# Gated multi-head cross-attention over a layer-normalized context, with residual

A Trainium2 kernel in Tile, and a series of changes to it. Each change is traced through the code, then its result is given.

The kernel handles 32 batches of 112 queries and 375 keys with 16 heads; a prologue scales and transposes the four weights into high and low halves, and a main loop then overlaps the stages of several batches. VectorE normalizes each context in place, TensorE computes the projections, scores and weighted sums in PSUM, ScalarE evaluates the exponentials, and GpSimd forms some of the low halves. Scores come from stacked F16 rows in `kst` and `qst`, where row 96 carries the mask and rows 97 and 98 subtract the row maximum. Most steps enter a heap with a position, and `drain` emits the steps in position order; the framework derives the waits from the reads and writes in that emission order. Several buffers are reused: the natural-layout weights overlay `qst_all`, `kst_all`, `vct_all` and `at_all` during the prologue, and tiles of one tag share the slots of their pool.

## The reference

~~~python
import numpy as np
import jax
import jax.numpy as jnp
def _softmax(x, axis=-1):
    return jax.nn.softmax(x, axis=axis)
def _gelu(x):
    return jax.nn.gelu(x, approximate=True)
def _silu(x):
    return jax.nn.silu(x)
def _sigmoid(x):
    return jax.nn.sigmoid(x)
def _layernorm(x, axis=-1, eps=1e-05):
    m = jnp.mean(x, axis=axis, keepdims=True)
    v = jnp.var(x, axis=axis, keepdims=True)
    return (x - m) / jnp.sqrt(v + eps)
def _scatter_add(tgt, idx, src, axis=0):
    return tgt.at[idx].add(src)
def _segment_sum(src, seg, n):
    return jax.ops.segment_sum(src, seg, n)
kernel_name = 'mk_xattn_seq_d1_seqx_r4_bc1146'
def setup_inputs(seed: int=0):
    np.random.seed(seed)
    _w = jnp.asarray
    def _rec_inputs():
        import jax
        import jax.numpy as jnp
        _rk = jax.random.key(seed)
        x = -0.0003929 + 0.9999 * jax.random.normal(jax.random.fold_in(_rk, 1), (32, 112, 512), jnp.float32)
        _lenS = 112 - jax.random.randint(jax.random.fold_in(_rk, 7), (32,), 0, max(1, 112 // 4) + 1, jnp.int32)
        _lenS2 = 375 - jax.random.randint(jax.random.fold_in(_rk, 8), (32,), 0, max(1, 375 // 4) + 1, jnp.int32)
        _ctx_2048P = jax.random.normal(jax.random.fold_in(_rk, 11), (32, 16, 512), jnp.float32)
        _ctx_2048c = jax.random.dirichlet(jax.random.fold_in(_rk, 511), 0.3 * jnp.ones((16,), jnp.float32), (32, 375))
        _ctx_2048t = jnp.einsum('bsk,bkd->bsd', _ctx_2048c, _ctx_2048P)
        _ctx_2048t = _ctx_2048t * jax.lax.rsqrt(jnp.mean(jnp.square(_ctx_2048t)) + 1e-12) * 0.953939
        ctx_2048 = -8.57375e-05 + 0.999917 * (_ctx_2048t + 0.3 * jax.random.normal(jax.random.fold_in(_rk, 611), (32, 375, 512), jnp.float32))
        _validS = jnp.arange(112)[None, :] < _lenS[:, None]
        _validS2 = jnp.arange(375)[None, :] < _lenS2[:, None]
        _causal = jnp.tril(jnp.ones((112, 112), dtype=bool))
        mask_BxS2_bf1 = jnp.ones((32, 375), dtype=bool)
        return (x, ctx_2048, mask_BxS2_bf1)
    x, ctx_2048, mask_BxS2_bf1 = _rec_inputs()
    def _L0_xattn_setup():
        import jax, jax.numpy as jnp
        import numpy as np
        HIDDEN = 512
        HEADS = 16
        HEAD_DIM = HIDDEN // HEADS
        LN_EPS = 1e-05
        GATE_INIT = 0.5
        def _layer_norm(x, gamma, beta):
            mu = jnp.mean(x, axis=-1, keepdims=True)
            var = jnp.mean(jnp.square(x - mu), axis=-1, keepdims=True)
            return (x - mu) * jax.lax.rsqrt(var + LN_EPS) * gamma + beta
        key = jax.random.key(seed)
        ks = jax.random.split(key, 8)
        B, T_TEXT, T_AUDIO = (4, 512, 375)
        s = 0.02
        return {'hidden_states': jax.random.normal(ks[0], (B, T_TEXT, HIDDEN), jnp.float32), 'audio_kv': jax.random.normal(ks[1], (B, T_AUDIO, HIDDEN), jnp.float32), 'audio_attention_mask': jnp.ones((B, T_AUDIO), dtype=bool), 'Wq': jax.random.normal(ks[2], (HIDDEN, HIDDEN), jnp.float32) * s, 'Wk': jax.random.normal(ks[3], (HIDDEN, HIDDEN), jnp.float32) * s, 'Wv': jax.random.normal(ks[4], (HIDDEN, HIDDEN), jnp.float32) * s, 'Wo': jax.random.normal(ks[5], (HIDDEN, HIDDEN), jnp.float32) * s, 'ln_gamma': jnp.ones((HIDDEN,), jnp.float32), 'ln_beta': jnp.zeros((HIDDEN,), jnp.float32), 'gate': jnp.array([GATE_INIT], jnp.float32)}
    _L0_xattn_all = _L0_xattn_setup()
    _L0_xattn_in = {k: v for k, v in _L0_xattn_all.items() if k in ('Wq', 'Wk', 'Wv', 'Wo', 'ln_gamma', 'ln_beta', 'gate')}
    del _L0_xattn_all
    return {'x': x, 'ctx_2048': ctx_2048, 'mask_BxS2_bf1': mask_BxS2_bf1, 'L0_xattn_Wq': _L0_xattn_in['Wq'], 'L0_xattn_Wk': _L0_xattn_in['Wk'], 'L0_xattn_Wv': _L0_xattn_in['Wv'], 'L0_xattn_Wo': _L0_xattn_in['Wo'], 'L0_xattn_ln_gamma': _L0_xattn_in['ln_gamma'], 'L0_xattn_ln_beta': _L0_xattn_in['ln_beta'], 'L0_xattn_gate': _L0_xattn_in['gate']}
def reference(x, ctx_2048, mask_BxS2_bf1, L0_xattn_Wq, L0_xattn_Wk, L0_xattn_Wv, L0_xattn_Wo, L0_xattn_ln_gamma, L0_xattn_ln_beta, L0_xattn_gate):
    import jax
    import jax.numpy as jnp
    def _L0_xattn_ref(hidden_states, audio_kv, audio_attention_mask, Wq, Wk, Wv, Wo, ln_gamma, ln_beta, gate):
        import jax, jax.numpy as jnp
        import numpy as np
        HIDDEN = 512
        HEADS = 16
        HEAD_DIM = HIDDEN // HEADS
        LN_EPS = 1e-05
        GATE_INIT = 0.5
        def _layer_norm(x, gamma, beta):
            mu = jnp.mean(x, axis=-1, keepdims=True)
            var = jnp.mean(jnp.square(x - mu), axis=-1, keepdims=True)
            return (x - mu) * jax.lax.rsqrt(var + LN_EPS) * gamma + beta
        B, Tt, D = hidden_states.shape
        Ta = audio_kv.shape[1]
        scale = HEAD_DIM ** (-0.5)
        a = _layer_norm(audio_kv, ln_gamma, ln_beta)
        Q = (hidden_states @ Wq.T).reshape(B, Tt, HEADS, HEAD_DIM).transpose(0, 2, 1, 3)
        K = (a @ Wk.T).reshape(B, Ta, HEADS, HEAD_DIM).transpose(0, 2, 1, 3)
        V = (a @ Wv.T).reshape(B, Ta, HEADS, HEAD_DIM).transpose(0, 2, 1, 3)
        scores = jnp.einsum('bhtd,bhsd->bhts', Q, K) * scale
        mask = audio_attention_mask[:, None, None, :]
        scores = jnp.where(mask, scores, jnp.float32(-jnp.inf))
        attn = jax.nn.softmax(scores, axis=-1)
        out = jnp.einsum('bhts,bhsd->bhtd', attn, V)
        out = out.transpose(0, 2, 1, 3).reshape(B, Tt, D)
        out = out @ Wo.T
        return hidden_states + jnp.tanh(gate) * out
    x = _L0_xattn_ref(x, ctx_2048, mask_BxS2_bf1, L0_xattn_Wq, L0_xattn_Wk, L0_xattn_Wv, L0_xattn_Wo, L0_xattn_ln_gamma, L0_xattn_ln_beta, L0_xattn_gate)
    return x
_drawn_inputs = setup_inputs
def setup_inputs(seed=0):
    import zlib
    import numpy as np
    out = dict(_drawn_inputs(seed))
    spreads = {'L0_xattn_ln_gamma': (1.0, 0.6), 'L0_xattn_ln_beta': (0.0, 0.8)}
    factors = {'L0_xattn_Wq': 8.0, 'L0_xattn_Wk': 8.0}
    for name, (base, spread) in spreads.items():
        noise = np.random.default_rng([zlib.crc32(name.encode()), seed]).standard_normal(out[name].shape)
        drawn = base * np.exp(spread * noise) if base else spread * noise
        out[name] = jnp.asarray(drawn.astype(out[name].dtype))
    for name, factor in factors.items():
        out[name] = (out[name] * factor).astype(out[name].dtype)
    return out
~~~

## The kernel

This version passes the check below.

~~~python
import heapq
import math
from contextlib import ExitStack
import concourse.bass as bass
import concourse.tile as tile
from concourse import mybir
from concourse.masks import make_identity
from concourse._compat import with_exitstack
F32 = mybir.dt.float32
F32R = mybir.dt.float32r
F16 = mybir.dt.float16
U32 = mybir.dt.uint32
AF = mybir.ActivationFunctionType
ALU = mybir.AluOpType
AX = mybir.AxisListType
PSUM = bass.MemoryType.PSUM
G = 4
H = 16
HD = 32
KT = 4
NC3 = 3
CP = 125
NAT = 9
CW = CP
NS = NC3 * CW
KP = NS + 3
VP = 2 * HD + 2
BIG = 32768.0
EXP_MASK = 0x7F800000
LOG_TOP = 12.0 * math.log(2.0)
EPS = 1e-5
SQRT_D = math.sqrt(512.0)
@with_exitstack
def xattn_kernel(
    ctx: ExitStack,
    tc: tile.TileContext,
    x: bass.AP,
    cx: bass.AP,
    mask: bass.AP,
    wq: bass.AP,
    wk: bass.AP,
    wv: bass.AP,
    wo: bass.AP,
    gamma: bass.AP,
    beta: bass.AP,
    gate: bass.AP,
    out: bass.AP,
):
    nc = tc.nc
    B, NQ, D = x.shape
    NG = B // G
    GQ = G * NQ
    AW = GQ + 16
    keep = ctx.enter_context(tc.tile_pool(name="keep", bufs=1))
    ps_pj = ctx.enter_context(tc.tile_pool(name="ps_pj", bufs=3, space=PSUM))
    ps_qk = ctx.enter_context(tc.tile_pool(name="ps_qk", bufs=2, space=PSUM))
    ps_mx = ctx.enter_context(tc.tile_pool(name="ps_mx", bufs=2, space=PSUM))
    ps_av = ctx.enter_context(tc.tile_pool(name="ps_av", bufs=1, space=PSUM))
    def kt(shape, dt, name):
        return keep.tile(shape, dt, name=name, tag=name)
    seq = [0]
    queue = []
    clock = [0.0]
    def put(pos, fn, *a):
        seq[0] += 1
        heapq.heappush(queue, (pos, seq[0], fn, a))
    def later(delay, fn, *a):
        put(clock[0] + delay, fn, *a)
    def drain():
        while queue:
            pos, _, fn, a = heapq.heappop(queue)
            clock[0] = pos
            fn(*a)
    def nm(s):
        seq[0] += 1
        return f"{s}_{seq[0]}"
    def bank():
        return ps_pj.tile([128, 512], F32, name=nm("pj"), tag="pj")
    ident = kt([128, 128], F32, "ident")
    wT = {}
    for w in "kvqo":
        dt = F16 if w in "kv" else F32R
        wT[w] = (kt([128, KT, D], dt, f"w{w}h"), kt([128, KT, D], dt, f"w{w}l"))
    bk = kt([128, KT], F32, "bk")
    bv = kt([128, KT], F32, "bv")
    qmx = kt([128, 1], F32, "qmx")
    tg = kt([128, 1], F32, "tg")
    mbias = kt([128, NC3, B], F32, "mbias")
    mrow = kt([B, KP], F16, "mrow")
    kst_all = kt([128, 2, H, KP], F16, "kst")
    qst_all = kt([128, 3, H, NQ], F16, "qst")
    vct_all = kt([128, 2, NC3, H, VP], F16, "vct")
    at_all = kt([128, 2, NAT, AW], F16, "at")
    kst = [kst_all[:, i] for i in range(2)]
    qst = [qst_all[:, i] for i in range(3)]
    vct = [vct_all[:, i] for i in range(2)]
    ath = [at_all[:, 0, i] for i in range(NAT)]
    atl = [at_all[:, 1, i] for i in range(NAT)]
    xh = tuple(kt([128, NC3 * D], F16, f"xh{i}") for i in range(2))
    aT_all = kt([128, 2, 2, NC3, KT, 128], F16, "aT")
    aT = [[aT_all[:, b, i] for i in range(2)] for b in range(2)]
    khi = kt([128, KT, KP], F16, "khi")
    klo = kt([128, KT, KP], F16, "klo")
    x_pool = ctx.enter_context(tc.tile_pool(name="x_pool", bufs=1))
    cx_pool = ctx.enter_context(tc.tile_pool(name="cx_pool", bufs=2))
    def load_ctx(b):
        t = cx_pool.tile([128, NC3, D], F32, name=nm("cx"), tag="cx")
        src = cx[b].rearrange("(p c) f -> p c f", c=NC3)
        nc.sync.dma_start(out=t[0:112], in_=src[0:112])
        nc.sync.dma_start(out=t[112:CP], in_=src[112:CP])
        return t
    st = {}
    def load_next(b):
        st["cx", b] = load_ctx(b)
    w_pool = ctx.enter_context(tc.tile_pool(name="w_pool", bufs=2))
    xt_pool = ctx.enter_context(tc.tile_pool(name="xt_pool", bufs=1))
    q_pool = ctx.enter_context(tc.tile_pool(name="q_pool", bufs=2))
    mhalf = kt([128, NC3], F32, "mhalf")
    half = kt([128, KT], F32, "half")
    def ln(b, gap=1.2, lag=2.0, lo_eng=None):
        lo_eng = lo_eng or nc.gpsimd
        t = st["cx", b]
        s6 = w_pool.tile([128, NC3, 6], F32, name=nm("s6"), tag="s6")
        mv = w_pool.tile([128, NC3, 2], F32, name=nm("mv"), tag="mv")
        rs = w_pool.tile([128, NC3], F32, name=nm("rs"), tag="rs")
        ve = w_pool.tile([128, NC3], F32, name=nm("ve"), tag="ve")
        def stats(c):
            ins = nc.vector.bn_stats(out=s6[:CP, c], in_=t[:CP, c])
            if b in (1, 2):
                tc.keep_in_program_order(ins)
            nc.vector.bn_aggr(out=mv[:CP, c], in_=s6[:CP, c])
        def rstd():
            nc.gpsimd.tensor_scalar(out=ve[:CP], in0=mv[:CP, :, 1], scalar1=EPS, scalar2=None, op0=ALU.add)
            nc.gpsimd.tensor_tensor(rs[:CP], ve[:CP], mhalf[:CP], op=ALU.pow)
        def norm(c):
            nc.vector.tensor_scalar(
                out=t[:CP, c],
                in0=t[:CP, c],
                scalar1=mv[:CP, c, 0:1],
                scalar2=rs[:CP, c : c + 1],
                op0=ALU.subtract,
                op1=ALU.mult,
            )
        def hi(c):
            nc.vector.tensor_copy(xh[0][:CP, D * c : D * c + D], t[:CP, c])
        def lo(c):
            lo_eng.tensor_tensor(
                xh[1][:CP, D * c : D * c + D], t[:CP, c], xh[0][:CP, D * c : D * c + D], op=ALU.subtract
            )
        def turn_over(i):
            nc.sync.dma_start(
                out=aT[b % 2][i].rearrange("p c k s -> p (c k) s"), in_=xh[i], transpose=True
            )
        for c in range(NC3):
            later(gap * c, stats, c)
            later(gap * (c + 3) + lag, norm, c)
            later(gap * (c + 3) + lag + 0.1, hi, c)
            later(gap * (c + 3) + lag + 0.2, lo, c)
        later(gap * 2 + 0.1, rstd)
        later(gap * 6 + lag, turn_over, 0)
        later(gap * 6 + lag + 1.0, turn_over, 1)
    def split3(p, lhs, rhs, data_left=True):
        pairs = ((0, 0), (0, 1), (1, 0)) if data_left else ((0, 0), (1, 0), (0, 1))
        fns = []
        for i, (a, b) in enumerate(pairs):
            for k in range(KT):
                first, last = i == 0 and k == 0, i == 2 and k == KT - 1
                fns.append((lhs(a, k), rhs(b, k), first, last))
        for l, r, f, s in fns:
            nc.tensor.matmul(p, l, r, start=f, stop=s)
    def k_proj(b, m):
        p = bank()
        a = aT[b % 2]
        split3(
            p[:, :NS].rearrange("p (c s) -> p c s", c=NC3),
            lambda i, k: wT["k"][i][:, k, 128 * m : 128 * m + 128],
            lambda i, k: a[i][:, :, k, 0:CP],
            data_left=False,
        )
        pv, hi, lo, bi = p[:, :NS], khi[:, m, 0:NS], klo[:, m, 0:NS], bk[:, m : m + 1]
        later(2.0, lambda: nc.scalar.activation(hi, pv, AF.Identity, bias=bi))
        later(
            2.8,
            lambda: nc.vector.scalar_tensor_tensor(
                out=lo, in0=pv, scalar=bi, in1=hi, op0=ALU.add, op1=ALU.subtract
            ),
        )
    def q_load(g):
        t = x_pool.tile([128, G, D], F32, name=nm("x"), tag="x")
        nc.sync.dma_start(out=t[:NQ], in_=x[G * g : G * g + G].rearrange("b q f -> q b f"))
        st["x", g] = t
    def over(t, off, n=KT):
        d = "a b c d"[: 2 * len(t.shape) - 3]
        f = t.rearrange(f"p {d} -> p ({d})")
        return f[:, off : off + 2 * n * D].bitcast(F32).rearrange("p (m i) -> p m i", m=n)
    nat = {
        "k": over(qst_all, 0),
        "q": over(kst_all, H * KP),
        "v": over(vct_all, 2 * NC3 * H * VP - 2 * KT * D),
        "o": over(at_all, 0),
    }
    def load_perm(t, w):
        for j in range(4):
            nc.sync.dma_start(
                out=t[32 * j : 32 * j + 32],
                in_=w[128 * j : 128 * j + 128].rearrange("(m d) i -> d m i", d=HD),
            )
    def load_nat(t, w):
        nc.sync.dma_start(out=t, in_=w.rearrange("(m p) i -> p m i", p=128))
    def spread_max(dst, col):
        p = ps_av.tile([128, 512], F32, name=nm("sp"), tag="av")
        n = col.shape[0]
        nc.tensor.matmul(p[:, :n], col.broadcast_to([n, 128]), ident[:n, :n], start=True, stop=True)
        later(0.5, lambda: nc.vector.tensor_reduce(out=dst, in_=p[:, :n], axis=AX.X, op=ALU.max))
    def pow2(dst, src):
        nc.vector.tensor_scalar(
            out=dst.bitcast(U32), in0=src.bitcast(U32), scalar1=EXP_MASK, scalar2=None, op0=ALU.bitwise_and
        )
    def k_stack(b, j):
        t = kst[b % 2]
        if j == 0:
            nc.sync.dma_start(out=t[96:97], in_=mrow[b : b + 1].unsqueeze(1).broadcast_to([1, H, KP]))
        for r, s in ((0, khi), (64, khi), (32, klo)):
            nc.sync.dma_start(out=t[r : r + 32, 4 * j : 4 * j + 4], in_=s[32 * j : 32 * j + 32])
    def v_proj(b, c):
        p = bank()
        a = aT[b % 2]
        split3(
            p,
            lambda i, k: a[i][:, c, k],
            lambda i, k: wT["v"][i][:, k],
        )
        v = vct[b % 2]
        pv = p[:CP].rearrange("p (h d) -> p h d", h=H)
        hi, lo = v[:CP, c, :, 0:HD], v[:CP, c, :, HD + 1 : VP - 1]
        later(2.7, lambda: nc.scalar.copy(hi, pv))
        later(3.5, lambda: nc.vector.tensor_tensor(lo, pv, hi, op=ALU.subtract))
    def q_scale(g, lag=2.5):
        t = st["x", g]
        ax = w_pool.tile([128, G + 1], F32, name=nm("ax"), tag="ax")
        d = q_pool.tile([128, 1], F32, name=nm("d"), tag="d")
        sc = q_pool.tile([128, 1], F32, name=nm("sc"), tag="sc", bufs=3)
        def top(i):
            nc.vector.tensor_reduce(
                out=ax[:NQ, i : i + 1], in_=t[:NQ, i], axis=AX.X, op=ALU.max, apply_absolute_value=True
            )
        def tops():
            nc.vector.tensor_reduce(out=ax[:NQ, G : G + 1], in_=ax[:NQ, 0:G], axis=AX.X, op=ALU.max)
            spread_max(d, ax[:NQ, G : G + 1])
        def fin():
            nc.vector.tensor_scalar(out=d, in0=d, scalar1=qmx, scalar2=1e-30, op0=ALU.mult, op1=ALU.max)
            pow2(sc, d)
            nc.vector.tensor_scalar(out=d, in0=sc, scalar1=1.0 / 1024.0, scalar2=None, op0=ALU.mult)
            nc.vector.reciprocal(d, d)
            nc.vector.tensor_scalar(
                out=sc, in0=sc, scalar1=1.0 / (1024.0 * math.sqrt(HD)), scalar2=None, op0=ALU.mult
            )
        for i in range(G):
            later(0.6 * i, top, i)
        later(lag, tops)
        later(lag + 0.9, fin)
        st["d", g] = d
        st["sc", g] = sc
        st["xT", g] = tuple(xt_pool.tile([128, KT, GQ], F32R, name=nm("xT"), tag=f"xT{i}") for i in range(2))
        st["q", g] = tuple(q_pool.tile([128, G, KT, NQ], F16, name=nm("q"), tag=f"q{i}") for i in range(2))
    def q_trans(g, k):
        t = st["x", g]
        hi, lo = st["xT", g]
        p = bank()
        for i in range(G):
            nc.tensor.transpose(
                p[:, NQ * i : NQ * i + NQ], t[:NQ, i, 128 * k : 128 * k + 128], ident[:NQ, :NQ]
            )
        later(0.5, lambda: nc.scalar.copy(hi[:, k], p[:, :GQ]))
        later(1.3, lambda: nc.vector.tensor_tensor(lo[:, k], p[:, :GQ], hi[:, k], op=ALU.subtract))
    def q_proj(g, m):
        p = bank()
        xT = st["xT", g]
        split3(
            p[:, :GQ],
            lambda i, k: wT["q"][i][:, k, 128 * m : 128 * m + 128],
            lambda i, k: xT[i][:, k],
            data_left=False,
        )
        hi, lo = st["q", g]
        d = st["d", g]
        pv = p[:, :GQ].rearrange("p (b q) -> p b q", b=G)
        later(2.4, lambda: nc.scalar.activation(hi[:, :, m], pv, AF.Copy, scale=d))
        later(
            3.2,
            lambda: nc.vector.scalar_tensor_tensor(
                out=lo[:, :, m], in0=pv, scalar=d, in1=hi[:, :, m], op0=ALU.mult, op1=ALU.subtract
            ),
        )
    def q_stack(b):
        g, i = divmod(b, G)
        hi, lo = st["q", g]
        t = qst[b % 3]
        for r, s in ((0, hi), (32, hi), (64, lo)):
            for j in range(4):
                nc.sync.dma_start(out=t[r : r + 32, 4 * j : 4 * j + 4], in_=s[32 * j : 32 * j + 32, i])
    def max_head(b, h):
        if h == 0:
            st["M", b] = w_pool.tile([128, H], F32, name=nm("M"), tag="M")
        p = ps_mx.tile([128, 512], F32, name=nm("mx"), tag="mx")
        nc.tensor.matmul(p[:NQ, :NS], qst[b % 3][:97, h], kst[b % 2][:97, h, 0:NS], start=True, stop=True)
        m = st["M", b][:NQ, h : h + 1]
        later(0.3, lambda: nc.vector.tensor_reduce(out=m, in_=p[:NQ, :NS], axis=AX.X, op=ALU.max))
    def max_rows(b):
        p = bank()
        nc.tensor.transpose(p[:H, :NQ], st["M", b][:NQ], ident[:NQ, :NQ])
        mm = w_pool.tile([H, 2, NQ], F16, name=nm("mm"), tag="mm")
        t = qst[b % 3]
        def rows():
            nc.vector.tensor_scalar(out=mm[:, 0], in0=p[:H, :NQ], scalar1=-1.0 / BIG, scalar2=None, op0=ALU.mult)
            nc.vector.scalar_tensor_tensor(
                out=mm[:, 1], in0=mm[:, 0], scalar=-BIG, in1=p[:H, :NQ], op0=ALU.mult, op1=ALU.subtract
            )
            for r in range(2):
                nc.sync.dma_start(out=t[97 + r : 98 + r], in_=mm[:, r])
        later(0.3, rows)
    def at_slot(b, g, c):
        return (3 * (4 * b + g) + c) % NAT
    def qk(b, g, c):
        p = ps_qk.tile([128, 512], F32, name=nm("qk"), tag="qk")
        k, q = kst[b % 2], qst[b % 3]
        for i in range(4):
            h = 4 * g + i
            nc.tensor.matmul(
                p[:, NQ * i : NQ * i + NQ], k[:99, h, CW * c : CW * c + 128], q[:99, h], start=True, stop=True
            )
        s = at_slot(b, g, c)
        e = e_pool.tile([128, D], F32, name=nm("e"), tag="e")
        sc = st["sc", b // G][:CP]
        bi = mbias[:CP, c, b : b + 1]
        hi, lo = ath[s][:CP, :GQ], atl[s][:CP, :GQ]
        later(0.3, lambda: nc.scalar.activation(e[:CP, :GQ], p[:CP, :GQ], AF.Exp, bias=bi, scale=sc))
        later(0.9, lambda: nc.scalar.copy(hi, e[:CP, :GQ]))
        later(1.7, lambda: nc.gpsimd.tensor_tensor(lo, e[:CP, :GQ], hi, op=ALU.subtract))
    def av(b, g):
        if g == 0:
            st["o", b] = o_pool.tile([128, H, HD], F32, name=nm("o"), tag="o")
        p = ps_av.tile([128, 512], F32, name=nm("av"), tag="av")
        p = p[:, : 4 * VP].rearrange("p (i v) -> p i v", i=4)
        v = vct[b % 2]
        for i in range(4):
            h = 4 * g + i
            for c in range(NC3):
                s = at_slot(b, g, c)
                nc.tensor.matmul(
                    p[:, i, 0 : VP - 1], ath[s][:CP, NQ * i : NQ * i + 128], v[:CP, c, h, 0 : VP - 1],
                    start=c == 0, stop=False, skip_group_check=True,
                )
            for c in range(NC3):
                s = at_slot(b, g, c)
                nc.tensor.matmul(
                    p[:, i, 0 : HD + 1], atl[s][:CP, NQ * i : NQ * i + 128], v[:CP, c, h, 0 : HD + 1],
                    start=False, stop=c == 2, skip_group_check=True,
                )
        t = w_pool.tile([128, 4, HD], F32, name=nm("t"), tag="t")
        u = w_pool.tile([128, 4, HD], F32, name=nm("u"), tag="u", bufs=1)
        r = w_pool.tile([128, 4, 1], F32, name=nm("r"), tag="r")
        o = st["o", b][:NQ, 4 * g : 4 * g + 4]
        def evac():
            nc.vector.reciprocal(r[:NQ], p[:NQ, :, HD : HD + 1])
            nc.vector.tensor_tensor(u[:NQ], p[:NQ, :, 0:HD], t[:NQ], op=ALU.add)
            nc.vector.tensor_tensor(o, u[:NQ], r[:NQ].broadcast_to([NQ, 4, HD]), op=ALU.mult)
        later(0.8, lambda: nc.scalar.copy(t[:NQ], p[:NQ, :, HD + 1 : VP - 1]))
        later(1.3, evac)
    def o_trans(b):
        xf = w_pool.tile([128, D], F32, name=nm("xf"), tag="xf")
        nc.sync.dma_start(out=xf[:NQ], in_=x[b])
        st["xf", b] = xf
        p = bank()
        o = st["o", b].rearrange("p h d -> p (h d)")
        for k in range(KT):
            nc.tensor.transpose(p[:, NQ * k : NQ * k + NQ], o[:NQ, 128 * k : 128 * k + 128], ident[:NQ, :NQ])
        oT = tuple(o_pool.tile([128, KT, NQ], F32R, name=nm("oT"), tag=f"oT{i}") for i in range(2))
        st["oT", b] = oT
        def his():
            for k in range(KT):
                nc.scalar.activation(oT[0][:, k], p[:, NQ * k : NQ * k + NQ], AF.Identity, bias=bv[:, k : k + 1])
        def los():
            for k in range(KT):
                nc.vector.scalar_tensor_tensor(
                    out=oT[1][:, k],
                    in0=p[:, NQ * k : NQ * k + NQ],
                    scalar=bv[:, k : k + 1],
                    in1=oT[0][:, k],
                    op0=ALU.add,
                    op1=ALU.subtract,
                )
        later(0.5, his)
        later(1.6, los)
    def o_proj(b):
        p = bank()
        oT = st["oT", b]
        split3(p[:NQ], lambda i, k: oT[i][:, k], lambda i, k: wT["o"][i][:, k])
        xf = st["xf", b]
        def fin():
            nc.vector.scalar_tensor_tensor(
                out=xf[:NQ], in0=p[:NQ], scalar=tg[:NQ], in1=xf[:NQ], op0=ALU.mult, op1=ALU.add
            )
            nc.sync.dma_start(out=out[b], in_=xf[:NQ])
        later(2.8, fin)
    e_pool = ctx.enter_context(tc.tile_pool(name="e_pool", bufs=3))
    with tc.tile_pool(name="prep", bufs=1) as prep:
        bb = over(at_all, 2 * KT * D, 1)[:, 0]
        g4 = prep.tile([2 * KT, 128], F32, name="g4")
        gT = prep.tile([128, 2 * KT], F32, name="gT")
        gmx = prep.tile([128, 1], F32, name="gmx")
        mk = prep.tile([B, CP * NC3], mybir.dt.uint8, name="mk")
        mf = prep.tile([B, NC3, CW], F32, name="mf")
        gt = prep.tile([128, 1], F32, name="gt")
        rbig = prep.tile([1, KP], F16, name="rbig")
        rone = prep.tile([1, KP], F16, name="rone")
        def small(name, n=KT):
            return prep.tile([128, n], F32, name=name)
        ss = {w: small(f"ss_{w}") for w in "kqv"}
        rn = {w: small(f"rn_{w}") for w in "kqv"}
        up = {w: small(f"up_{w}") for w in "kv"}
        dn = {w: small(f"dn_{w}") for w in "kv"}
        gm = small("gm", 1)
        bm = small("bm", 1)
        ones = small("ones", 1)
        sb = small("sb")
        bias = {"k": bk, "v": bv}
        def norm_a(w, m, sq):
            nc.scalar.activation(sq, nat[w][:, m], AF.Square, accum_out=ss[w][:, m : m + 1])
        def norm_v(w, m, sq):
            nc.vector.scalar_tensor_tensor(
                out=sq, in0=nat[w][:, m], scalar=1.0, in1=nat[w][:, m], op0=ALU.mult, op1=ALU.mult,
                accum_out=ss[w][:, m : m + 1],
            )
        def norms(w):
            nc.gpsimd.tensor_scalar(out=ss[w], in0=ss[w], scalar1=1e-30, scalar2=None, op0=ALU.max)
            nc.gpsimd.tensor_tensor(rn[w], ss[w], half, op=ALU.pow)
        def dot(w, m):
            t = e_pool.tile([128, D], F32, name=nm("dot"), tag="e")
            nc.gpsimd.tensor_tensor(t, nat[w][:, m], bb, op=ALU.mult)
            later(4.0, lambda: nc.scalar.activation(t, t, AF.Copy, accum_out=bias[w][:, m : m + 1]))
        def dot_v(w, m):
            nc.vector.scalar_tensor_tensor(
                out=sq[1], in0=nat[w][:, m], scalar=1.0, in1=bb, op0=ALU.mult, op1=ALU.mult,
                accum_out=bias[w][:, m : m + 1],
            )
        def factors(w):
            nc.vector.tensor_scalar(out=rn[w], in0=rn[w], scalar1=gmx, scalar2=1e-30, op0=ALU.mult, op1=ALU.max)
            pow2(dn[w], rn[w])
            nc.vector.tensor_scalar(out=dn[w], in0=dn[w], scalar1=1.0 / 1024.0, scalar2=None, op0=ALU.mult)
            nc.vector.reciprocal(up[w], dn[w])
        def scale_v(w, m, by):
            nc.vector.tensor_scalar(
                out=nat[w][:, m], in0=nat[w][:, m], scalar1=by[:, m : m + 1], scalar2=None, op0=ALU.mult
            )
        def scale_a(w, m, by):
            nc.scalar.activation(nat[w][:, m], nat[w][:, m], AF.Copy, scale=by[:, m : m + 1])
        def turn_raw(w, k, rows):
            hi, lo = wT[w][0][:, k], wT[w][1][:, k]
            p = bank()
            for m in range(KT):
                nc.tensor.transpose(p[:, 128 * m : 128 * m + 128], nat[w][:, m, 128 * k : 128 * k + 128], ident)
            s = rows[:, k : k + 1]
            t = e_pool.tile([128, D], F32, name=nm("raw"), tag="e")
            later(0.5, lambda: nc.scalar.activation(t, p, AF.Copy, scale=s))
            later(1.0, lambda: nc.scalar.activation(hi, p, AF.Copy, scale=s))
            later(1.6, lambda: nc.gpsimd.tensor_tensor(lo, t, hi, op=ALU.subtract))
        def turn(w, k, rows=None):
            hi, lo = wT[w][0][:, k], wT[w][1][:, k]
            p = bank()
            for m in range(KT):
                nc.tensor.transpose(p[:, 128 * m : 128 * m + 128], nat[w][:, m, 128 * k : 128 * k + 128], ident)
            if rows is None:
                later(0.5, lambda: nc.scalar.copy(hi, p))
                later(1.1, lambda: nc.vector.tensor_tensor(lo, p, hi, op=ALU.subtract))
            else:
                s = rows[:, k : k + 1]
                later(0.5, lambda: nc.scalar.activation(hi, p, AF.Copy, scale=s))
                later(
                    1.1,
                    lambda: nc.vector.scalar_tensor_tensor(
                        out=lo, in0=p, scalar=s, in1=hi, op0=ALU.mult, op1=ALU.subtract
                    ),
                )
        def gamma_cols():
            p = bank()
            nc.tensor.transpose(p[:, : 2 * KT], g4, ident[: 2 * KT, : 2 * KT])
            nc.vector.tensor_copy(gT, p[:, : 2 * KT])
            nc.vector.tensor_reduce(out=gm, in_=gT[:, :KT], axis=AX.X, op=ALU.max, apply_absolute_value=True)
            nc.vector.scalar_tensor_tensor(
                out=sb, in0=gT[:, KT:], scalar=1.0, in1=gT[:, KT:], op0=ALU.mult, op1=ALU.mult, accum_out=bm
            )
            q = bank()
            nc.tensor.matmul(q[:, :128], gm.broadcast_to([128, 128]), ident, start=True, stop=True)
            nc.tensor.matmul(q[:, 128:129], bm.broadcast_to([128, 128]), ones, start=True, stop=True)
            def total():
                nc.vector.tensor_reduce(out=gmx, in_=q[:, :128], axis=AX.X, op=ALU.max)
                nc.vector.tensor_scalar(out=bm, in0=q[:, 128:129], scalar1=1e-30, scalar2=None, op0=ALU.max)
                nc.gpsimd.tensor_tensor(bm, bm, half[:, 0:1], op=ALU.pow)
                nc.vector.scalar_tensor_tensor(
                    out=gmx, in0=gmx, scalar=SQRT_D, in1=bm, op0=ALU.mult, op1=ALU.add
                )
            later(0.5, total)
        def q_bound():
            nc.vector.tensor_reduce(out=qmx, in_=rn["q"], axis=AX.X, op=ALU.max)
            spread_max(qmx, qmx)
            later(0.6, lambda: nc.vector.tensor_scalar(out=qmx, in0=qmx, scalar1=SQRT_D, scalar2=None, op0=ALU.mult))
        def masks():
            nc.vector.tensor_copy(mf, mk.rearrange("b (p c) -> b c p", c=NC3))
            nc.vector.memset(mrow, 0.0)
            nc.vector.tensor_scalar(
                out=mrow[:, 0:NS].rearrange("b (c p) -> b c p", c=NC3),
                in0=mf,
                scalar1=BIG,
                scalar2=-BIG,
                op0=ALU.mult,
                op1=ALU.add,
            )
            p = bank()
            for c in range(NC3):
                nc.tensor.transpose(p[:CW, c * B : c * B + B], mf[:, c], ident[:B, :B])
            nc.vector.tensor_scalar(
                out=mbias[:CW],
                in0=p[:CW, : NC3 * B].rearrange("p (c b) -> p c b", c=NC3),
                scalar1=1e30,
                scalar2=-1e30,
                op0=ALU.mult,
                op1=ALU.add,
            )
            nc.vector.tensor_scalar(out=mbias[:CW], in0=mbias[:CW], scalar1=LOG_TOP, scalar2=None, op0=ALU.add)
        def const_rows():
            for t in qst:
                nc.sync.dma_start(out=t[96:97], in_=rbig[:, 0:NQ].unsqueeze(1).broadcast_to([1, H, NQ]))
            for t in kst:
                nc.sync.dma_start(out=t[97:98], in_=rbig.unsqueeze(1).broadcast_to([1, H, KP]))
                nc.sync.dma_start(out=t[98:99], in_=rone.unsqueeze(1).broadcast_to([1, H, KP]))
        def pads():
            nc.gpsimd.memset(khi[:, :, NS:KP], 0.0)
            nc.gpsimd.memset(klo[:, :, NS:KP], 0.0)
            nc.gpsimd.memset(vct_all[:, :, :, :, HD : HD + 1], 1.0)
        with tc.manual_schedule():
            make_identity(nc, ident)
            nc.gpsimd.memset(half, 0.5)
            nc.gpsimd.memset(ones, 1.0)
            nc.gpsimd.memset(mhalf, -0.5)
            for i in range(2):
                nc.gpsimd.memset(xh[i][96:128], 0.0)
            nc.gpsimd.memset(rbig, BIG)
            nc.gpsimd.memset(rone, 1.0)
            nc.scalar.activation(tg, half[:, 0:1], AF.Exp)
            nc.sync.dma_start(out=g4[:KT], in_=gamma.rearrange("(k p) -> k p", p=128))
            nc.sync.dma_start(out=g4[KT:], in_=beta.rearrange("(k p) -> k p", p=128))
            load_next(0)
            load_perm(nat["k"], wk)
            nc.sync.dma_start(out=bb, in_=beta.partition_broadcast(128))
            load_perm(nat["q"], wq)
            q_load(0)
            nc.sync.dma_start(out=mk, in_=mask)
            nc.sync.dma_start(out=gt, in_=gate.partition_broadcast(128))
            load_nat(nat["v"], wv)
            if B > 1:
                load_next(1)
            load_nat(nat["o"], wo)
            sq = [ps_qk.tile([128, D], F32, name=nm("sq"), tag="qk") for _ in range(2)]
            def warm(n):
                p = ps_mx.tile([128, 512], F32, name=nm("warm"), tag="mx")
                for _ in range(n):
                    nc.tensor.matmul(p[:, :128], ident, ident, start=True, stop=True)
            put(3.5, gamma_cols)
            put(5.0, ln, 0, 0.7, 1.2, nc.vector)
            put(5.1, warm, 12)
            for m in range(3):
                put(8.7 + 0.65 * m, norm_a, "k", m, sq[0])
            put(9.7, norm_v, "k", 3, sq[1])
            put(10.8, norms, "k")
            for m in range(3):
                put(10.3 + 0.6 * m, dot_v, "k", m)
            put(12.1, factors, "k")
            put(12.7, scale_v, "k", 0, up["k"])
            put(12.7, scale_a, "k", 1, up["k"])
            put(13.1, scale_v, "k", 2, up["k"])
            put(13.3, scale_a, "k", 3, up["k"])
            put(12.4, warm, 6)
            for k in range(KT):
                put(13.9 + 0.5 * k, turn, "k", k, gT)
            put(17.9, dot_v, "k", 3)
            put(18.5, lambda: nc.vector.tensor_tensor(bk, bk, up["k"], op=ALU.mult))
            for m in range(KT):
                put(16.9 + 1.95 * m, k_proj, 0, m)
                put(18.6 + 0.4 * m, scale_v, "q", m, dn["k"])
                put(19.0 + 0.65 * m, norm_a, "q", m, sq[0])
                put(17.5 + 1.2 * m, dot, "v", m)
            put(20.3, q_scale, 0, 5.0)
            put(22.0, norms, "q")
            put(23.6, q_bound)
            put(20.75, turn, "q", 0)
            put(22.65, turn, "q", 1)
            put(23.1, turn, "q", 2)
            put(24.65, turn, "q", 3)
            put(22.7, q_trans, 0, 0)
            put(23.2, q_trans, 0, 1)
            put(24.7, q_trans, 0, 2)
            put(25.1, q_trans, 0, 3)
            put(26.0, const_rows)
            for m in range(KT):
                put(26.5 + 2.3 * m, q_proj, 0, m)
                put(25.6 + 0.65 * m, norm_a, "v", m, sq[1])
                put(29.7 + 0.4 * m, scale_v, "v", m, up["v"])
            put(28.0, norms, "v")
            put(29.0, factors, "v")
            put(31.3, lambda: nc.vector.tensor_tensor(bv, bv, up["v"], op=ALU.mult))
            for k in range(KT):
                put((31.15, 31.2, 33.45, 33.5)[k], turn, "v", k, gT)
            put(34.0, pads)
            drain()
        masks()
        nc.scalar.activation(tg, gt, AF.Tanh)
        for k in range(KT):
            turn_raw("o", k, dn["v"])
            drain()
        nc.gpsimd.memset(at_all[:, :, :, GQ:AW], 0.0)
        drain()
    o_pool = ctx.enter_context(tc.tile_pool(name="o_pool", bufs=1))
    if NG > 1:
        q_load(1)
    if B > 2:
        load_next(2)
    ctx.enter_context(tc.manual_schedule(engines={mybir.EngineType.SP}))
    L = 30.4
    for t in range(B):
        z = t * L
        if t:
            for m in range(KT):
                put(z + 2.57 * m, k_proj, t, m)
        f = z if t else -10.0
        for j in range(4):
            put(f + 12.0 + 2.0 * j, k_stack, t, j)
        put(f + 1.0, q_stack, t)
        for c in range(NC3):
            put(f + 10.3 + 4.1 * c, v_proj, t, c)
        for h in range(H):
            put(z + 17.0 + 1.55 * h, max_head, t, h)
        put(z + 42.2, max_rows, t)
        if t + 1 < B:
            put(f + 3.0, ln, t + 1)
        if t + 3 < B:
            put(z + 23.0, load_next, t + 3)
        g, r = divmod(t, G)
        g += 1
        if g < NG:
            if r == 0:
                put(z + 0.3, q_scale, g)
                for k in range(KT):
                    put(z + 2.58 + 2.57 * k, q_trans, g, k)
            if r == 1 and g + 1 < NG:
                put(z + 23.1, q_load, g + 1)
            put(z + 26.3, q_proj, g, r)
        for hg in range(4):
            for c in range(NC3):
                put(z + 46.0 + 2.0 * (3 * hg + c), qk, t, hg, c)
            put(z + 46.0 + 6.0 * hg + 7.6, av, t, hg)
        put(z + 2 * L + 15.0, o_trans, t)
        put(z + 2 * L + 22.8, o_proj, t)
    drain()
_INS = (
    "x",
    "ctx_2048",
    "mask_BxS2_bf1",
    "L0_xattn_Wq",
    "L0_xattn_Wk",
    "L0_xattn_Wv",
    "L0_xattn_Wo",
    "L0_xattn_ln_gamma",
    "L0_xattn_ln_beta",
    "L0_xattn_gate",
)
def kernel(**inputs):
    import numpy as _np
    import concourse.bacc as _bacc
    from concourse.bass_utils import run_bass_kernel_spmd as _run
    nc = _bacc.Bacc("TRN2", target_bir_lowering=False, num_devices=1)
    arrays, args = {}, []
    for name in _INS:
        a = _np.ascontiguousarray(inputs[name])
        if a.dtype == _np.bool_:
            a = a.view(_np.uint8)
        arrays[f"in_{name}_dram"] = a
        args.append(nc.dram_tensor(f"in_{name}_dram", a.shape, mybir.dt.from_np(a.dtype), kind="ExternalInput").ap())
    shape = tuple(inputs["x"].shape)
    args.append(nc.dram_tensor("out_0_dram", shape, F32, kind="ExternalOutput").ap())
    with tile.TileContext(nc, schedule_with_timeline_sim=True) as tc:
        xattn_kernel(tc, *args)
    r = _run(nc, [arrays], core_ids=[0])
    return r.results[0]["out_0_dram"]
~~~

## The check

Each version is built for the chip and then run in the instruction-level simulator with its race detector on. The run must end, and the outputs must be finite and agree with the reference within bounds. A version can fail by a data race (a PSUM bank conflict among them), a semaphore race, a deadlock, NaN or inf, wrong values, a read of memory that it has not written, or a refusal by the build. The simulator fills memory that was never written with NaN and refuses most reads of bytes that still belong to an earlier tile. Tile gives a tile its slot at its first write; tiles of one tag take their slots in the order in which the code first writes them, while other ready work may be reordered; a deadlock over slots is found when the kernel is built.

## Change 1, to the kernel above

This one passes the check and is taken as given; some later changes start from it.

~~~diff
--- before.py
+++ after.py
@@ -506,7 +506,8 @@
             spread_max(qmx, qmx)
             later(0.6, lambda: nc.vector.tensor_scalar(out=qmx, in0=qmx, scalar1=SQRT_D, scalar2=None, op0=ALU.mult))
         def masks():
-            nc.vector.tensor_copy(mf, mk.rearrange("b (p c) -> b c p", c=NC3))
+            nc.vector.memset(mf, 0.0)
+            nc.vector.tensor_copy(mf[:, :, 0:CP], mk.rearrange("b (p c) -> b c p", c=NC3))
             nc.vector.memset(mrow, 0.0)
             nc.vector.tensor_scalar(
                 out=mrow[:, 0:NS].rearrange("b (c p) -> b c p", c=NC3),
~~~

## Change 2, on top of change 1

~~~diff
--- before.py
+++ after.py
@@ -20,10 +20,10 @@
 KT = 4
 NC3 = 3
 CP = 125
-NAT = 9
-CW = CP
+NAT = 6
+CW = 126
 NS = NC3 * CW
-KP = NS + 3
+KP = NS + 2
 VP = 2 * HD + 2
 BIG = 32768.0
 EXP_MASK = 0x7F800000
@@ -79,8 +79,7 @@
     ident = kt([128, 128], F32, "ident")
     wT = {}
     for w in "kvqo":
-        dt = F16 if w in "kv" else F32R
-        wT[w] = (kt([128, KT, D], dt, f"w{w}h"), kt([128, KT, D], dt, f"w{w}l"))
+        wT[w] = (kt([128, KT, D], F32R, f"w{w}h"), kt([128, KT, D], F32R, f"w{w}l"))
     bk = kt([128, KT], F32, "bk")
     bv = kt([128, KT], F32, "bv")
     qmx = kt([128, 1], F32, "qmx")
@@ -96,9 +95,8 @@
     vct = [vct_all[:, i] for i in range(2)]
     ath = [at_all[:, 0, i] for i in range(NAT)]
     atl = [at_all[:, 1, i] for i in range(NAT)]
-    xh = tuple(kt([128, NC3 * D], F16, f"xh{i}") for i in range(2))
-    aT_all = kt([128, 2, 2, NC3, KT, 128], F16, "aT")
-    aT = [[aT_all[:, b, i] for i in range(2)] for b in range(2)]
+    aTh = kt([128, KT, NC3, CW], F32R, "aTh")
+    aTl = kt([128, KT, NC3, CW], F32R, "aTl")
     khi = kt([128, KT, KP], F16, "khi")
     klo = kt([128, KT, KP], F16, "klo")
     x_pool = ctx.enter_context(tc.tile_pool(name="x_pool", bufs=1))
@@ -117,8 +115,7 @@
     q_pool = ctx.enter_context(tc.tile_pool(name="q_pool", bufs=2))
     mhalf = kt([128, NC3], F32, "mhalf")
     half = kt([128, KT], F32, "half")
-    def ln(b, gap=1.2, lag=2.0, lo_eng=None):
-        lo_eng = lo_eng or nc.gpsimd
+    def ln(b, gap=1.2, lag=2.0):
         t = st["cx", b]
         s6 = w_pool.tile([128, NC3, 6], F32, name=nm("s6"), tag="s6")
         mv = w_pool.tile([128, NC3, 2], F32, name=nm("mv"), tag="mv")
@@ -141,24 +138,19 @@
                 op0=ALU.subtract,
                 op1=ALU.mult,
             )
-        def hi(c):
-            nc.vector.tensor_copy(xh[0][:CP, D * c : D * c + D], t[:CP, c])
-        def lo(c):
-            lo_eng.tensor_tensor(
-                xh[1][:CP, D * c : D * c + D], t[:CP, c], xh[0][:CP, D * c : D * c + D], op=ALU.subtract
-            )
-        def turn_over(i):
-            nc.sync.dma_start(
-                out=aT[b % 2][i].rearrange("p c k s -> p (c k) s"), in_=xh[i], transpose=True
-            )
         for c in range(NC3):
             later(gap * c, stats, c)
             later(gap * (c + 3) + lag, norm, c)
-            later(gap * (c + 3) + lag + 0.1, hi, c)
-            later(gap * (c + 3) + lag + 0.2, lo, c)
         later(gap * 2 + 0.1, rstd)
-        later(gap * 6 + lag, turn_over, 0)
-        later(gap * 6 + lag + 1.0, turn_over, 1)
+    def t_chunk(b, c):
+        t = st["cx", b]
+        p = bank()
+        for k in range(KT):
+            nc.tensor.transpose(p[:, 128 * k : 128 * k + CP], t[:CP, c, 128 * k : 128 * k + 128], ident[:CP, :CP])
+        pv = p.rearrange("p (k s) -> p k s", k=KT)[:, :, 0:CP]
+        hi, lo = aTh[:, :, c, 0:CP], aTl[:, :, c, 0:CP]
+        later(0.5, lambda: nc.scalar.copy(hi, pv))
+        later(1.3, lambda: nc.vector.tensor_tensor(lo, pv, hi, op=ALU.subtract))
     def split3(p, lhs, rhs, data_left=True):
         pairs = ((0, 0), (0, 1), (1, 0)) if data_left else ((0, 0), (1, 0), (0, 1))
         fns = []
@@ -170,11 +162,11 @@
             nc.tensor.matmul(p, l, r, start=f, stop=s)
     def k_proj(b, m):
         p = bank()
-        a = aT[b % 2]
+        a = (aTh, aTl)
         split3(
-            p[:, :NS].rearrange("p (c s) -> p c s", c=NC3),
+            p[:, :NS],
             lambda i, k: wT["k"][i][:, k, 128 * m : 128 * m + 128],
-            lambda i, k: a[i][:, :, k, 0:CP],
+            lambda i, k: a[i][:, k].rearrange("p c s -> p (c s)"),
             data_left=False,
         )
         pv, hi, lo, bi = p[:, :NS], khi[:, m, 0:NS], klo[:, m, 0:NS], bk[:, m : m + 1]
@@ -224,10 +216,10 @@
             nc.sync.dma_start(out=t[r : r + 32, 4 * j : 4 * j + 4], in_=s[32 * j : 32 * j + 32])
     def v_proj(b, c):
         p = bank()
-        a = aT[b % 2]
+        a = (aTh, aTl)
         split3(
-            p,
-            lambda i, k: a[i][:, c, k],
+            p[:CP],
+            lambda i, k: a[i][:, k, c, 0:CP],
             lambda i, k: wT["v"][i][:, k],
         )
         v = vct[b % 2]
@@ -335,7 +327,7 @@
         bi = mbias[:CP, c, b : b + 1]
         hi, lo = ath[s][:CP, :GQ], atl[s][:CP, :GQ]
         later(0.3, lambda: nc.scalar.activation(e[:CP, :GQ], p[:CP, :GQ], AF.Exp, bias=bi, scale=sc))
-        later(0.9, lambda: nc.scalar.copy(hi, e[:CP, :GQ]))
+        later(0.9, lambda: nc.scalar.activation(hi, p[:CP, :GQ], AF.Exp, bias=bi, scale=sc))
         later(1.7, lambda: nc.gpsimd.tensor_tensor(lo, e[:CP, :GQ], hi, op=ALU.subtract))
     def av(b, g):
         if g == 0:
@@ -544,8 +536,8 @@
             nc.gpsimd.memset(half, 0.5)
             nc.gpsimd.memset(ones, 1.0)
             nc.gpsimd.memset(mhalf, -0.5)
-            for i in range(2):
-                nc.gpsimd.memset(xh[i][96:128], 0.0)
+            nc.gpsimd.memset(aTh[:, :, :, CP:CW].bitcast(F32), 0.0)
+            nc.gpsimd.memset(aTl[:, :, :, CP:CW].bitcast(F32), 0.0)
             nc.gpsimd.memset(rbig, BIG)
             nc.gpsimd.memset(rone, 1.0)
             nc.scalar.activation(tg, half[:, 0:1], AF.Exp)
@@ -568,7 +560,7 @@
                 for _ in range(n):
                     nc.tensor.matmul(p[:, :128], ident, ident, start=True, stop=True)
             put(3.5, gamma_cols)
-            put(5.0, ln, 0, 0.7, 1.2, nc.vector)
+            put(5.0, ln, 0, 0.7, 1.2)
             put(5.1, warm, 12)
             for m in range(3):
                 put(8.7 + 0.65 * m, norm_a, "k", m, sq[0])
@@ -581,6 +573,8 @@
             put(12.7, scale_a, "k", 1, up["k"])
             put(13.1, scale_v, "k", 2, up["k"])
             put(13.3, scale_a, "k", 3, up["k"])
+            for c in range(NC3):
+                put(10.4 + 0.5 * c, t_chunk, 0, c)
             put(12.4, warm, 6)
             for k in range(KT):
                 put(13.9 + 0.5 * k, turn, "k", k, gT)
@@ -626,7 +620,6 @@
         q_load(1)
     if B > 2:
         load_next(2)
-    ctx.enter_context(tc.manual_schedule(engines={mybir.EngineType.SP}))
     L = 30.4
     for t in range(B):
         z = t * L
@@ -639,6 +632,8 @@
         put(f + 1.0, q_stack, t)
         for c in range(NC3):
             put(f + 10.3 + 4.1 * c, v_proj, t, c)
+            if t + 1 < B:
+                put(f + 13.8 + 4.1 * c, t_chunk, t + 1, c)
         for h in range(H):
             put(z + 17.0 + 1.55 * h, max_head, t, h)
         put(z + 42.2, max_rows, t)
~~~

The change pads each context chunk to 126 columns, cuts `NAT` to 6, and replaces the DMA transposes into `aT` by `t_chunk` transposes into single-buffered F32R `aTh` and `aTl`. Two things are to be checked: whether `t_chunk` refills each chunk only after the previous batch's `k_proj` and `v_proj` have read it, and whether the added column stays defined and masked through `khi`, `mrow` and `mbias`.

`v_proj(t, c)` stands at `f + 10.3 + 4.1 * c` and `t_chunk(t + 1, c)` at `f + 13.8 + 4.1 * c`, with its writes 0.5 and 1.3 later. `k_proj(t, m)` ends at z + 7.71, or in the prologue for batch 0. Both readers of a chunk are thus emitted before its refill, and the refill waits on them. The last `norm` of `ln(t + 1)` precedes the first `t_chunk` by 2.8. The last refill is at z + 23.3, before `k_proj(t + 1, 0)` at z + 30.4.

Column 125 of `aTh` and `aTl` is zeroed once, and `t_chunk` writes only `0:CP`. There `khi` and `klo` hold the split of `bk`, which is defined. `mf` keeps 0 there, so `mrow` is -32768, and times `BIG` that is -2^30 in `max_head`. `qk` reads up to 252 + 128 = 380 = `KP`, the last two columns cleared by `pads`, and exponentiates only `p[:CP]` with `mbias[:CP]`.

With `NAT` 6, `av(b, g)` at offset 6g + 7.6 is emitted before `qk(b, g + 2, 0)` at 6g + 12 reuses its slots; `qk(b + 1, 0, 0)`, at 30.4, follows even `av(b, 3)` at 25.6.

Verdict: it passes the check.

Result: the version passed the check.

## Change 3, to the kernel above

~~~diff
--- before.py
+++ after.py
@@ -20,10 +20,10 @@
 KT = 4
 NC3 = 3
 CP = 125
-NAT = 9
-CW = CP
+NAT = 6
+CW = 126
 NS = NC3 * CW
-KP = NS + 3
+KP = NS + 2
 VP = 2 * HD + 2
 BIG = 32768.0
 EXP_MASK = 0x7F800000
~~~

The change sets `NAT` to 6, `CW` to 126 and `KP` to `NS + 2`, and edits nothing else. Two things are to be checked: whether the `masks` copy from the rearranged `mk` has the same shape as `mf`, and whether the `k_proj` output view of `p[:, :NS]` has the same chunk width as its moving operand `a[i][:, :, k, 0:CP]`.

At `CW` 126, `mf` is 32 by 3 by 126, while `mk` still has `CP * NC3` bytes per row and rearranges to 32 by 3 by 125. The line `nc.vector.tensor_copy(mf, mk.rearrange("b (p c) -> b c p", c=NC3))` therefore joins two different shapes, a fault of its own. It is not met first: `masks()` is called only after the `drain()` that closes the `with tc.manual_schedule():` block, and that `drain()` already emits `k_proj(0, 0)` from position 16.9.

In `k_proj` the output is `p[:, :NS].rearrange("p (c s) -> p c s", c=NC3)`. `NS` is now 3 · 126 = 378, so each of the three chunks is 126 wide. The moving operand `a[i][:, :, k, 0:CP]` still takes 125 columns from each chunk, 3 · 125 = 375 in all.

A matmul yields one output column for each moving column, so 375 columns cannot fill an output of 378. The first `nc.tensor.matmul(p, l, r, start=f, stop=s)` that `split3` emits for `k_proj(0, 0)` is refused while the kernel is being built.

Verdict: the build refuses it.

Result: the version was refused by the build.

~~~text
AssertionError: matmul output free dimension mismatch: expected 375 (rhs free dimension), but got 378
  line 615, in xattn_kernel: drain()
  line 73, in drain: fn(*a)
  line 174, in k_proj: split3(
  line 170, in split3: nc.tensor.matmul(p, l, r, start=f, stop=s)
~~~

## Change 4, on top of change 2

~~~diff
--- before.py
+++ after.py
@@ -620,6 +620,7 @@
         q_load(1)
     if B > 2:
         load_next(2)
+    ctx.enter_context(tc.manual_schedule(engines={mybir.EngineType.SP}))
     L = 30.4
     for t in range(B):
         z = t * L
@@ -632,8 +633,6 @@
         put(f + 1.0, q_stack, t)
         for c in range(NC3):
             put(f + 10.3 + 4.1 * c, v_proj, t, c)
-            if t + 1 < B:
-                put(f + 13.8 + 4.1 * c, t_chunk, t + 1, c)
         for h in range(H):
             put(z + 17.0 + 1.55 * h, max_head, t, h)
         put(z + 42.2, max_rows, t)
~~~

The change puts the main loop's SP instructions under `tc.manual_schedule` and removes the loop's `t_chunk` calls. Two things are to be checked: whether `aTh` and `aTl` hold the normalized context of batch `t` when `k_proj` and `v_proj` read them, and whether no SP DMA waits on work that needs a DMA later in SP order.

`t_chunk` fills columns `0:CP` of `aTh` and `aTl`, and after the removal its one remaining call is `put(10.4 + 0.5 * c, t_chunk, 0, c)` in the prologue. That fills all three chunks with the normalized context of batch 0. `ln(1)` then normalizes the `cx` tile of batch 1 in place, but `k_proj(1, m)`, from position 30.4 on, reads `a = (aTh, aTl)`, which still hold batch 0. `v_proj(1, c)` reads the same bytes, and so it goes on for each t up to 31.

On SP, `load_next(t + 3)` at z + 23.0 needs the slot of tile t + 1, last touched by `norm` at f + 11.0, and the DMAs that `norm` needs are the two of the load of that tile, issued earlier. `k_stack` waits for the evacuations of `k_proj`, emitted by z + 10.51. Nothing here closes a circle, so the run goes to its end.

Every byte read is defined and finite. Batches 1 to 31 attend with their own queries to the keys and values of batch 0, and that result, times `tg`, is added to `x`. Only batch 0 is right, so the output disagrees with the reference.

Verdict: it gives wrong values.

Result: the version gave wrong values.

~~~text
output 0 (32, 112, 512): relative error 1.658e-01 (under 2e-2 is asked for); farthest at (20, 19, 440): 0.1578027904033661 for -0.7131605744361877
~~~

## Change 5, on top of change 2

~~~diff
--- before.py
+++ after.py
@@ -332,8 +332,7 @@
     def av(b, g):
         if g == 0:
             st["o", b] = o_pool.tile([128, H, HD], F32, name=nm("o"), tag="o")
-        p = ps_av.tile([128, 512], F32, name=nm("av"), tag="av")
-        p = p[:, : 4 * VP].rearrange("p (i v) -> p i v", i=4)
+        p = ps_av.tile([128, 4, VP], F32, name=nm("av"), tag="av")
         v = vct[b % 2]
         for i in range(4):
             h = 4 * g + i
@@ -596,7 +595,7 @@
             put(23.2, q_trans, 0, 1)
             put(24.7, q_trans, 0, 2)
             put(25.1, q_trans, 0, 3)
-            put(26.0, const_rows)
+            put(23.0, const_rows)
             for m in range(KT):
                 put(26.5 + 2.3 * m, q_proj, 0, m)
                 put(25.6 + 0.65 * m, norm_a, "v", m, sq[1])
~~~

The change allocates the `av` PSUM tile directly as `[128, 4, VP]` and moves `const_rows` from position 26.0 to 23.0. Two things are to be checked: whether the `av` tile, sharing its tag with `spread_max`, keeps its matmul outputs within one bank, and whether all reads of `nat["k"]` and `nat["q"]` precede the `const_rows` writes to the `qst` and `kst` bytes they overlay.

Four rows of `VP` = 66 fp32 values take 1056 bytes, inside one 2 KiB bank, and the slot of tag `av` is large enough for the `[128, 512]` tile of `spread_max`. Head i starts at column 66i, where the rearranged slice had put it. This place holds.

`nat["k"]` overlays `qst_all`, and its last read is `dot_v` at 17.9. `nat["q"]` is `over(kst_all, H * KP)`, the first 4096 F16 elements of `kst[1]`, and `turn` reads it at 20.75, 22.65, 23.1 and 24.65. `const_rows` at 23.0 is emitted before the last two, so their transposes wait for its DMAs and read its constants. Row 97 then holds pairs of F16 32768.0, 0x7800 each; read as F32, 0x78007800 is about 1.04e34.

Blocks 2 and 3 of `wT["q"]` carry that number in column 97 of each group of 128. `q_proj(0, 0)` multiplies it by `x` into partition 97. `d` comes from row norms taken by 20.95, so it does not shrink the sum. The F16 `hi` tile of `q` cannot hold it, and that partition becomes infinite.

Verdict: it produces NaN or inf.

Result: the version produced NaN or inf.

~~~text
NonfiniteError: q_140_338 has 448 nonfinite elements, 0.78125%
~~~

## Change 6, on top of change 1

~~~diff
--- before.py
+++ after.py
@@ -340,8 +340,7 @@
     def av(b, g):
         if g == 0:
             st["o", b] = o_pool.tile([128, H, HD], F32, name=nm("o"), tag="o")
-        p = ps_av.tile([128, 512], F32, name=nm("av"), tag="av")
-        p = p[:, : 4 * VP].rearrange("p (i v) -> p i v", i=4)
+        p = ps_av.tile([128, 4, VP], F32, name=nm("av"), tag="av")
         v = vct[b % 2]
         for i in range(4):
             h = 4 * g + i
~~~

The change allocates the `av` PSUM tile directly as `[128, 4, VP]` in place of a rearranged slice of a `[128, 512]` tile. Two things are to be checked: whether the matmul outputs and the `evac` reads address the same columns within one bank as before, and whether this tile and the `[128, 512]` tile of `spread_max` can share the one slot of tag `av`.

`VP` is 2 · 32 + 2 = 66, so `[128, 4, VP]` has 264 fp32 columns, 1056 bytes, and head i begins at column 66i. `p[:, : 4 * VP].rearrange("p (i v) -> p i v", i=4)` gave the same map from (i, v) to column. The matmuls write v in `0 : VP - 1` and `0 : HD + 1`; the copy into `t` reads 33 to 64 and `evac` reads 0 to 32, all written. The Trainium skill's page "PSUM — Partial Sum Buffer" says that a first matmul clears a bank's written-bits but not its data, and head i finishes before head i + 1 starts, so the finished columns survive.

Tiles of one tag share slots sized to the largest, here the 2 KiB of `spread_max`, and `ps_av` has one. In the loop `spread_max` is emitted at z + 2.8 and its reduce at z + 3.3. Around it, `av(t - 2, 1)` at z - 1.2 has its `evac` at z + 0.1, and `av(t - 2, 2)` comes at z + 4.8. Each owner's last read thus precedes the next owner's first write. At t = 0 the first `av` comes only at 53.6.

Verdict: it passes the check.

Result: the version passed the check.
